# A change to a kernel

A Trainium2 kernel in raw Bass. Each change is traced through the code before it is run; then its result is given, and at the end why.

## The kernel

This version passes the check below. Parts that the changes do not touch are left out, as marked.

~~~python
from contextlib import ExitStack
import numpy as np
import concourse.bass as bass
from concourse import mybir
ALU = mybir.AluOpType
ACT = mybir.ActivationFunctionType
F32 = mybir.dt.float32
BF16 = mybir.dt.bfloat16
I32 = mybir.dt.int32
U8 = mybir.dt.uint8
AX_X = mybir.AxisListType.X
P = 128
B, S, D, E = 64, 64, 256, 128
G = 8
GROUPS = B // G
T = G * S
PAIRS = G // 2
DT = D // P
# ... lines 19 to 26 left out
NEG = -3.3e38
EPS_RMS, EPS_LN = 1e-6, 1e-5
GAINS = ["L0_norm_w", "L0_b_gate", "L1_ln_q_g", "L1_ln_q_b", "L1_ln_ff_g", "L1_ln_ff_b",
         "L2_ln_in_w", "L2_ln_post_cross_w", "L2_ln_post_attn_w",
         "L3_ln_in_w", "L3_ln_post_cross_w", "L3_ln_post_attn_w"]
def projection_order():
    uses = [("in", "x", 0), ("in", "x", 1), ("in", "ctx"), ("mem", 0), ("mem", 1), ("memN", 0), ("memN", 1),
            ("gate", 0), ("gate", 1), ("norm", 0)]
    uses += [("mean", 1), ("norm", 1)]
    for j in range(JT):
        uses += [("l1k", j), ("l1v", j), ("l1q", j)]
    uses += [("mean", 2), ("norm", 2)] + [("l1h", j) for j in range(L1_FF // P)]
# ... lines 39 to 47 stand in the diff
    uses += [("out", 0), ("out", 1)]
    return {key: n for n, key in enumerate(uses)}
PROJ = projection_order()
L1_U = 1
def SELF_U(layer):
    return 1 + JT + 16 * (layer - 2)
def CROSS_U(layer):
    return SELF_U(layer) + 8
def xattn_kernel(nc, a, out):
    ctx = ExitStack()
    def sb(name, shape, dt=F32):
        return ctx.enter_context(nc.sbuf_tensor(name, shape, dt))
    def pb(name):
        return ctx.enter_context(nc.psum_tensor(name, [P, T], F32))
# ... lines 62 to 65 left out
    def turn_sem(name):
        s = sem(name)
        sems.append(s)
        return s
# ... lines 70 to 76 left out
    w_qkv, w_dense, w_cq, w_ckv, w_cdense, w_g, w_u, w_down = ({} for _ in range(8))
    for n in (2, 3):
        w_cq[n] = sb(f"w{n}_cq", [P, DT, E])
        w_ckv[n] = sb(f"w{n}_ckv", [P, 2 * E])
        w_cdense[n] = sb(f"w{n}_cdense", [P, D])
        for e in "lv":
            w_qkv[n, e] = sb(f"w{n}_{e}_qkv", [P, DT, 3 * D])
            w_dense[n, e] = sb(f"w{n}_{e}_dense", [P, DT, D])
            w_g[n, e] = sb(f"w{n}_{e}_gate", [P, DT, FF])
# ... lines 86 to 98 stand in the diff
    xT = sb("xT", [P, DT, T])
    ctxT = sb("ctxT", [P, T])
    xn = sb("xn", [P, DT, T])
# ... lines 102 to 114 stand in the diff
    def part(at, *shape):
        n = int(np.prod(shape))
# ... lines 117 to 134 left out
    kbd = part(A_K, 2, 2, 8 * S)
    v_self = part(A_VS, G, 8, 32)
    v_cross = part(A_VC, 2, 2, 8, 32)
    qk = part(A_QK, 4, T)
# ... lines 139 to 146 left out
    o_bank = pb("o_bank")
    acc = [pb("acc0"), pb("acc1")]
    s_const = sem("s_const")
    s_setup = sem("s_setup")
# ... lines 151 to 157 left out
    scores_ready = turn_sem("scores_ready")
    maxed = turn_sem("maxed")
    shifted = turn_sem("shifted")
    exped = turn_sem("exped")
    summed = turn_sem("summed")
    rcp_ready = turn_sem("rcp_ready")
    probs_ready = turn_sem("probs_ready")
    pt_full = turn_sem("pt_full")
    pt_ready = turn_sem("pt_ready")
    pv_done = turn_sem("pv_done")
    o_taken = turn_sem("o_taken")
# ... lines 169 to 172 left out
    bias_ready = turn_sem("bias_ready")
# ... lines 174 to 182 left out
    res_done = turn_sem("res_done")
    centred = turn_sem("centred")
    sq_ready = turn_sem("sq_ready")
# ... lines 186 to 192 stand in the diff
    l1_q_ready = turn_sem("l1_q_ready")
# ... lines 194 to 197 left out
    qk_ready = turn_sem("qk_ready")
    cosined = turn_sem("cosined")
# ... lines 200 to 206 stand in the diff
    silu_ready = turn_sem("silu_ready")
# ... lines 208 to 216 left out
    def fill(pe, key):
        n = PROJ[key]
        if n >= 2:
            pe.wait_ge(proj_free[n % 2], n // 2)
        return proj_bank[n % 2]
    def full(key):
        return proj_full[PROJ[key] % 2]
    def free(key):
        return proj_free[PROJ[key] % 2]
    def wait_full(eng, key):
        n = PROJ[key]
        eng.wait_ge(proj_full[n % 2], n // 2 + 1)
        return proj_bank[n % 2]
    def gain(name, m):
# ... lines 231 to 250 stand in the diff
            q.dma_start(Ebuf[0:S, 2, S:S + 1], a["c_index"]).then_inc(s_const, 16)
            q.dma_start(Ebuf[0:2, 2, 128:256], a["c_parity"]).then_inc(s_const, 16)
            q.dma_start(gate_scalars[:, 0:1], a["L1_attn_gate"].rearrange("(o n) -> o n", o=1).broadcast_to([P, 1])).then_inc(s_const, 16)
# ... lines 254 to 280 left out
                    load_w(w_down[n, e][0:FR, FT - 1, :], down[(FT - 1) * P:FF, :], n)
# ... lines 282 to 293 stand in the diff
            nc.vector.tensor_scalar(wrap, pos, 0.0, float(S), ALU.is_lt, ALU.mult).then_inc(s_table, 1)
            dve.wait_ge(s_table, 2)
            nc.vector.tensor_tensor(pos, pos, wrap, ALU.add).then_inc(s_table, 1)
# ... lines 297 to 305 left out
        def _(pe):
            pe.wait_ge(s_table, 5)
            for n in range(2):
                last = nc.tensor.matmul(proj_bank[0][:, n * S:(n + 1) * S], Ebuf[0:S, 1, n * P:(n + 1) * P],
                                        Ebuf[0:S, 2, 384:384 + S], start=True, stop=True)
# ... lines 311 to 321 stand in the diff
            def _(q):
                q.wait_ge(pv_done, SELF_U(3) + 8)
# ... lines 324 to 328 left out
            @block.tensor
# ... lines 330 to 336 stand in the diff
                        last = nc.tensor.transpose(pt_bank[:, c * P:(c + 1) * P], Ebuf[:, u % 3, c * P:(c + 1) * P], ident[:, :])
# ... lines 338 to 407 left out
                for j in range(JT + 2):
# ... lines 409 to 424 left out
                    if j < JT:
                        u = L1_U + j
                        pe.wait_ge(shifted, u - 1)
                        pe.wait_ge(l1_k_ready, j + 1)
# ... lines 429 to 435 stand in the diff
                                last = mm(sc[64 * r:64 * r + 64, p * P:(p + 1) * P], l1_q[:, j % 2, n * S:(n + 1) * S],
                                          l1_kbd[:, j % 2, n, :], start=False, stop=True, skip_group_check=True)
                        last.then_inc(scores_ready, 1)
# ... lines 439 to 461 left out
                for j in range(NF + 1):
# ... lines 463 to 469 left out
                    if j >= 1:
# ... lines 471 to 474 left out
                        for m in range(DT):
# ... lines 476 to 486 stand in the diff
                            last = mm(by_batch(b[0:rows, :])[:, :, LATE:S], w_v[k], by_batch(src_v[k])[:, :, LATE:S],
                                      start=False, stop=(k == len(w_v) - 1), skip_group_check=True)
                    return last
                def layer(n, every):
                    li = n - 2
# ... lines 492 to 506 stand in the diff
                            p = 2 * i + c
                            for k, (e, src) in enumerate((e, src) for e, src in (("l", xn), ("v", xv)) for _ in range(DT)):
# ... lines 509 to 528 stand in the diff
                    def self_pv(i):
                        u, t, p = SELF_U(n) + i, i // PAIRS, i % PAIRS
                        pe.wait_ge(pt_ready, u + 1)
                        pe.wait_ge(o_taken, u)
                        for c in range(4):
# ... lines 534 to 549 stand in the diff
                                [w_dense[n, "v"][:, k, m * P:(m + 1) * P] for k in range(DT)],
                                [xn[:, k, :] for k in range(DT)], [xv[:, k, :] for k in range(DT)], every
                                ).then_inc(full(("dense", n, m)), 1)
# ... lines 553 to 574 stand in the diff
                    def cross_pv(i):
                        u, p, r8 = CROSS_U(n) + i, i // 2, i % 2
                        pe.wait_ge(pt_ready, u + 1)
                        pe.wait_ge(o_taken, u)
                        pe.wait_ge(vc_ready, 4 * li + p + 1)
                        for r in range(2):
                            for c in range(4):
# ... lines 582 to 587 stand in the diff
                        if i < 8:
# ... lines 589 to 593 left out
                    pe.wait_ge(o_taken, CROSS_U(n) + 8)
                    for m in range(DT):
                        b = fill(pe, ("cdense", n, m))
# ... lines 597 to 604 stand in the diff
                            for key, w in (("g", w_g), ("u", w_u)):
# ... lines 606 to 613 stand in the diff
                            pe.wait_ge(hl_ready, FT * li + t + 1)
                            pe.wait_ge(hv_ready, FT * li + t + 1)
# ... lines 616 to 644 left out
            def _(act):
                A = nc.scalar.activation
# ... lines 647 to 651 left out
                def pt_copy(u, cols):
# ... lines 653 to 655 left out
                    A(PT[:, u % 2, 0:cols], pt_bank[:, 0:cols], ACT.Copy).then_inc(pt_ready, 1)
                def squares(src, ready, count):
# ... lines 658 to 668 stand in the diff
                    act.wait_ge(xT_loaded, m + 1)
                    act.sem_inc(free(("in", "x", m)), 1)
# ... lines 671 to 681 left out
                act.wait_ge(pv_done, 1)
                for m in range(DT):
# ... lines 684 to 689 stand in the diff
                    A(xn[:, m, :], b[:, :], ACT.Sigmoid, bias=gain("L0_b_gate", m)).then_inc(gate_ready, 1)
# ... lines 691 to 699 stand in the diff
                        b = wait_full(act, ("l1k", j))
# ... lines 701 to 713 left out
                    if j >= 1:
                        pt_copy(L1_U + j - 1, T)
# ... lines 716 to 722 stand in the diff
                        act.wait_ge(w2_done, j - 2)
                    A(l1_hid[:, j % 3, :], b[:, :], ACT.Gelu).then_inc(hid_ready, 1)
                    act.wait_ge(hid_ready, j + 1)
                    act.sem_inc(free(("l1h", j)), 1)
# ... lines 727 to 733 stand in the diff
                        act.wait_ge(qk_ready, 4 * li + i + 1)
                        act.sem_inc(free(("qk", n, i)), 1)
                    act.wait_ge(v_zeroed, 1)
                    for i in range(2):
                        b = wait_full(act, ("v", n, i))
                        for r in range(2):
                            for e in range(2):
                                src = b[64 * r:64 * r + 64, :].rearrange("p (c h e d) -> p c h e d", c=2, h=8, e=2)[:, :, :, e, :]
                                dst = v_self[64 * e:64 * e + 64, 4 * i + r:4 * i + r + 3:2, :, 16 * e:16 * e + 16]
# ... lines 743 to 751 left out
                    b = wait_full(act, ("ck", n))
                    A(qk[:, 1, :], b[:, :], ACT.Copy).then_inc(ck_ready, 1)
# ... lines 754 to 771 stand in the diff
                        last.then_inc(vc_ready, 1)
                    cross_values(0)
# ... lines 774 to 789 stand in the diff
                        if j >= 2:
                            act.wait_ge(hv_ready, FT * li + j - 1)
# ... lines 792 to 799 left out
            def _(dve):
                V = nc.vector
                def groups(v, g):
                    return v.rearrange("p (g s) -> p g s", s=S)
                def shift_unit(u, g):
# ... lines 805 to 812 left out
                    V.tensor_tensor(groups(Ebuf[:, u % 3, 0:g * S], g), sc,
# ... lines 814 to 826 stand in the diff
                def plain_norm(n, name, dst, ready):
                    dve.wait_ge(rstd_ready, n + 1)
                    for m in range(DT):
# ... lines 830 to 836 stand in the diff
                V.tensor_tensor(by_batch(is_v[:, :])[:, :, 0:S - 1], same[:, :, 0:S - 1], same[:, :, 1:S], ALU.mult).then_inc(mask_step, 1)
# ... lines 838 to 904 left out
                dve.wait_ge(res_done, 6)
# ... lines 906 to 929 stand in the diff
                        u, t, p = SELF_U(n) + i, i // PAIRS, i % PAIRS
# ... lines 931 to 954 stand in the diff
                        residual(("dense", n, m), m)
                        dve.wait_ge(res_done, 6 * li + 6 + m + 1)
                        dve.sem_inc(free(("dense", n, m)), 1)
                    plain_norm(3 * n - 2, f"L{n}_ln_post_cross_w", xn, xn_ready)
                    def cross_keys(p):
                        if p == 0:
# ... lines 961 to 988 stand in the diff
                        dve.wait_ge(silu_ready, FT * li + j + 1)
                        V.tensor_tensor(silu_g[0:rows, j % 2, :], silu_g[0:rows, j % 2, :], b[0:rows, :], ALU.mult).then_inc(h_ready, 1)
# ... lines 991 to 998 left out
            def _(pool):
                G_ = nc.gpsimd
                def prob_unit(u, g):
# ... lines 1002 to 1031 stand in the diff
                        if j >= 2:
                            pool.wait_ge(down_done, FT * li + j - 1)
# ... lines 1034 to 1040 left out
def kernel(**inputs):
# ... lines 1042 to 1044 left out
    rows = {"x": np.asarray(inputs["x"]).reshape(B * S, D), "ctx": np.asarray(inputs["ctx_1024"]).reshape(B * S, E),
# ... lines 1046 to 1054 left out
    for j in range(P):
        turn[j + half if j % HD < half else j - half, j] = -1.0 if j % HD < half else 1.0
# ... lines 1057 to 1062 stand in the diff
    rows["c_cos_sin"] = np.concatenate([np.cos(angle), np.sin(angle)], 1).astype(np.float32)
# ... lines 1064 to 1073 left out
~~~

## The check

Each version is built for the chip and then run in the instruction-level simulator with its race detector on. The run must end, and the outputs must be finite and agree with the reference within bounds. A version can fail by a data race, a semaphore race, a deadlock, NaN or inf, wrong values, a read of memory that it has not written, or a refusal by the build. The simulator fills memory that was never written with NaN and refuses most reads of bytes that still belong to an earlier tile.

## Change 1, to the kernel above

~~~diff
--- before.py
+++ after.py
@@ -39,9 +39,9 @@
     for layer in (2, 3):
         n = 3 * layer - 3
         uses += [("norm", n)]
-        uses += [("qk", layer, i) for i in range(4)] + [("v", layer, i) for i in range(2)]
-        uses += [("rot", layer, i) for i in range(4)] + [("dense", layer, m) for m in range(DT)]
-        uses += [("ck", layer), ("norm", n + 1), ("cq", layer), ("cv", layer)]
+        uses += [("qk", layer, i) for i in range(4)] + [("rot", layer, i) for i in range(4)]
+        uses += [("v", layer, i) for i in range(2)] + [("dense", layer, m) for m in range(DT)]
+        uses += [("ck", layer), ("norm", n + 1), ("cv", layer), ("cq", layer)]
         uses += [("cdense", layer, m) for m in range(DT)] + [("norm", n + 2)]
         for j in range(FT):
             uses += [("g", layer, j), ("u", layer, j)]
@@ -86,13 +86,17 @@
             w_u[n, e] = sb(f"w{n}_{e}_up", [P, DT, FF])
             w_down[n, e] = sb(f"w{n}_{e}_down", [P, FT, D])
     gains = sb("gains", [P, len(GAINS), DT])
-    gate_scalars = sb("gate_scalars", [P, 2])
-    eps = sb("eps", [P, 2])
+    small = sb("small", [P, 8])
+    gate_scalars = small[:, 0:2]
+    norm_consts = small[:, 4:7]
+    warm = small[:, 7:8]
     ident = sb("ident", [P, P])
     rotate = sb("rotate", [P, P])
     ones = sb("ones", [P, P])
     cos_sin = sb("cos_sin", [P, 2, S])
-    head_rows = sb("head_rows", [P, 2, 8])
+    head_rows = sb("head_rows", [P, 2, 8], BF16)
+    self_sum = sb("self_sum", [P, 32])
+    cross_sum = sb("cross_sum", [P, 48])
     ident_bf = sb("ident_bf", [P, P], BF16)
     causal_bf = sb("causal_bf", [P, S], BF16)
     parity_bf = sb("parity_bf", [2, P], BF16)
@@ -102,13 +106,15 @@
     xv = sb("xv", [P, DT, T])
     is_v = sb("is_v", [P, T], BF16)
     is_l = sb("is_l", [P, T], BF16)
-    early = sb("early", [P, 2])
-    media_raw = sb("media_raw", [2, PAIRS, S], U8)
-    media_bias = sb("media_bias", [2, PAIRS, S], BF16)
+    early = small[:, 2:4]
+    media = sb("media", [P, PAIRS * S // 2])
+    media_bias = media[0:2, :].bitcast(BF16).rearrange("p (a s) -> p a s", s=S)
+    media_words = media[64:66, 0:PAIRS * S // 4].bitcast(I32)
+    media_raw = media[64:66, 0:PAIRS * S // 4].bitcast(U8).rearrange("p (a s) -> p a s", s=S)
     Ebuf = sb("Ebuf", [P, 3, T])
     PT = sb("PT", [P, 2, T])
     row_max = sb("row_max", [P, 2, 8])
-    row_sum = sb("row_sum", [P, 2, 8])
+    row_sum = sb("row_sum", [P, 8])
     row_rcp = sb("row_rcp", [P, 3, 8])
     arena = sb("arena", [P, 7168])
     A_K, A_VS, A_VC, A_QK = 0, 2048, 4096, 5120
@@ -186,7 +192,12 @@
     ln_step = turn_sem("ln_step")
     rstd_ready = turn_sem("rstd_ready")
     norm_step = turn_sem("norm_step")
-    rstd_v_ready = turn_sem("rstd_v_ready")
+    mean_sq_ready = turn_sem("mean_sq_ready")
+    pre_step = turn_sem("pre_step")
+    inverted = turn_sem("inverted")
+    att_split = turn_sem("att_split")
+    att_ready = turn_sem("att_ready")
+    cv_ready = turn_sem("cv_ready")
     xn_ready = turn_sem("xn_ready")
     xv_ready = turn_sem("xv_ready")
     l1_k_ready = turn_sem("l1_k_ready")
@@ -200,7 +211,7 @@
     sined = turn_sem("sined")
     roped = turn_sem("roped")
     v_ready = turn_sem("v_ready")
-    kbd_ready = turn_sem("kbd_ready")
+    kbd_ready = [turn_sem(f"kbd{r}_ready") for r in range(2)]
     cq_ready = turn_sem("cq_ready")
     ck_ready = turn_sem("ck_ready")
     vc_ready = turn_sem("vc_ready")
@@ -231,20 +242,26 @@
         return gains[:, GAINS.index(name), m:m + 1]
     def by_batch(v):
         return v.rearrange("p (b s) -> p b s", s=S)
+    def key_blocks(kind, tile, p, r, slot):
+        return (kbd[:, slot, r, :].rearrange("p (h s) -> p h s", h=8),
+                qk[:, tile, p * P + r * S:p * P + (r + 1) * S].unsqueeze(1).broadcast_to([P, 8, S]),
+                head_rows[:, kind, :].unsqueeze(2).broadcast_to([P, 8, S]))
     def load_group(q, i, done):
         rows = a["x"].rearrange("(g t p) d -> g p t d", g=GROUPS, p=P)[i]
         q.dma_start(x_raw, rows).then_inc(done, 16)
         rows = a["ctx"].rearrange("(g t p) d -> g p t d", g=GROUPS, p=P)[i]
         q.dma_start(ctx_raw, rows).then_inc(done, 16)
         q.dma_start(tt_raw, a["types"].rearrange("(g o t) -> g o t", g=GROUPS, o=1)[i].broadcast_to([P, T])).then_inc(done, 16)
-        q.dma_start(media_raw[:, :, :].bitcast(I32), a["media_mask"].rearrange("(g b r) s -> g r b s", g=GROUPS, r=2)[i]).then_inc(done, 16)
+        q.dma_start(media_words.rearrange("p (a s) -> p a s", a=PAIRS), a["media_mask"].rearrange("(g b r) s -> g r b s", g=GROUPS, r=2)[i]).then_inc(done, 16)
     with nc.Block() as block:
         @block.sync
         def _(q):
             load_group(q, 0, s_first)
             q.dma_start(ident[:, :], a["c_ident"]).then_inc(s_const, 16)
             q.dma_start(rotate[:, :], a["c_rotate"]).then_inc(s_const, 16)
-            q.dma_start(head_rows[:, :, :], a["c_head_rows"]).then_inc(s_const, 16)
+            q.dma_start(Ebuf[:, 0, 64:80], a["c_head_rows"]).then_inc(s_const, 16)
+            q.dma_start(self_sum[:, :], a["c_self_sum"]).then_inc(s_const, 16)
+            q.dma_start(cross_sum[:, :], a["c_cross_sum"]).then_inc(s_const, 16)
             q.dma_start(Ebuf[:, 0, 0:S], a["c_causal"]).then_inc(s_const, 16)
             q.dma_start(Ebuf[0:S, 1, 0:2 * P], a["c_cos_sin"]).then_inc(s_const, 16)
             q.dma_start(Ebuf[0:S, 2, 0:S].bitcast(I32), a["positions"].broadcast_to([S, S])).then_inc(s_const, 16)
@@ -282,12 +299,14 @@
         @block.vector
         def _(dve):
             nc.vector.memset(ones[:, :], 1.0).then_inc(s_setup, 1)
-            nc.vector.memset(eps[:, 0:1], EPS_RMS).then_inc(s_setup, 1)
-            nc.vector.memset(eps[:, 1:2], EPS_LN).then_inc(s_setup, 1)
-            dve.wait_ge(s_const, 16 * (10 + len(GAINS)))
+            nc.vector.memset(norm_consts[:, 0:1], EPS_RMS).then_inc(s_setup, 1)
+            nc.vector.memset(norm_consts[:, 1:2], EPS_LN).then_inc(s_setup, 1)
+            nc.vector.memset(norm_consts[:, 2:3], -0.5).then_inc(s_setup, 1)
+            dve.wait_ge(s_const, 16 * (12 + len(GAINS)))
             nc.vector.tensor_copy(ident_bf[:, :], ident[:, :]).then_inc(s_setup, 1)
             nc.vector.tensor_copy(causal_bf[:, :], Ebuf[:, 0, 0:S]).then_inc(s_setup, 1)
             nc.vector.tensor_copy(parity_bf[:, :], Ebuf[0:2, 2, 128:256]).then_inc(s_setup, 1)
+            nc.vector.tensor_copy(head_rows[:, :, :], Ebuf[:, 0, 64:80].rearrange("p (a h) -> p a h", a=2)).then_inc(s_setup, 1)
             pos, wrap, hot = Ebuf[0:S, 2, 256:256 + S], Ebuf[0:S, 2, 320:320 + S], Ebuf[0:S, 2, 384:384 + S]
             nc.vector.tensor_copy(pos, Ebuf[0:S, 2, 0:S].bitcast(I32)).then_inc(s_table, 1)
             dve.wait_ge(s_table, 1)
@@ -311,11 +330,11 @@
             last.then_inc(s_table, 1)
         @block.scalar
         def _(act):
-            act.wait_ge(s_const, 16 * (10 + len(GAINS)))
+            act.wait_ge(s_const, 16 * (12 + len(GAINS)))
             nc.scalar.activation(gate_scalars[:, :], gate_scalars[:, :], ACT.Tanh).then_inc(s_setup, 1)
         @block.gpsimd
         def _(pool):
-            pool.wait_ge(s_setup, 7)
+            pool.wait_ge(s_setup, 9)
     with nc.Fori(0, GROUPS) as turn:
         with nc.Block() as block:
             @block.sync
@@ -330,7 +349,10 @@
             def _(pe):
                 mm = nc.tensor.matmul
                 def transposes_unit(u, cols):
-                    pe.wait_ge(probs_ready, u + 1)
+                    if u < SELF_U(2):
+                        pe.wait_ge(probs_ready, u + 1)
+                    else:
+                        pe.wait_ge(exped, u + 1)
                     if u >= 1:
                         pe.wait_ge(pt_ready, u)
                     for c in range(cols // P):
@@ -429,7 +451,7 @@
                         pe.wait_ge(l1_q_ready, j + 1)
                         sc = score_bank[u % 2]
                         mm(sc[:, :].rearrange("p (b h s) -> p b h s", b=PAIRS, h=2), parity_bf[:, :],
-                           media_bias[:, :, :].unsqueeze(2).broadcast_to([2, PAIRS, 2, S]), start=True, stop=True)
+                           media_bias.unsqueeze(2).broadcast_to([2, PAIRS, 2, S]), start=True, stop=True)
                         for p in range(PAIRS):
                             for r in range(2):
                                 n = 2 * p + r
@@ -476,11 +498,14 @@
                             last = mm(acc[m][:, :], w_2[:, t, m * P:(m + 1) * P], l1_hid[:, t % 3, :],
                                       start=(t == 0), stop=(t == NF - 1))
                         last.then_inc(w2_done, 1)
-                def experts(b, rows, w_l, w_v, src_l, src_v, every, last_stop=True):
-                    k_rows = P
+                def experts(b, rows, w_l, w_v, src_l, src_v, every, need=None):
                     for k in range(len(w_l)):
+                        if need:
+                            pe.wait_ge(xn_ready, need[0] + k + 1)
                         mm(b[0:rows, :], w_l[k], src_l[k], start=(k == 0), stop=(not every and k == len(w_l) - 1))
                     for k in range(len(w_v)):
+                        if need:
+                            pe.wait_ge(xv_ready, need[1] + k + 1)
                         if every:
                             last = mm(b[0:rows, :], w_v[k], src_v[k], start=False, stop=(k == len(w_v) - 1))
                         else:
@@ -492,15 +517,17 @@
                     pe.wait_ge(w_loaded[n], 16 * (4 + 3 + 8))
                     norm_sums(3 * n - 3, sq_ready, 2 * (3 * n - 3) + 2)
                     xn_base, xv_base = 4 + 6 * li, 4 * li
-                    pe.wait_ge(xn_ready, xn_base + 2)
-                    pe.wait_ge(xv_ready, xv_base + 2)
                     for i in range(4):
                         b = fill(pe, ("qk", n, i))
                         at = (i // 2) * P + (D if i % 2 == 0 else 0)
                         experts(b, P, [w_qkv[n, "l"][:, k, at:at + P] for k in range(DT)],
                                 [w_qkv[n, "v"][:, k, at:at + P] for k in range(DT)],
-                                [xn[:, k, :] for k in range(DT)], [xv[:, k, :] for k in range(DT)], every
-                                ).then_inc(full(("qk", n, i)), 1)
+                                [xn[:, k, :] for k in range(DT)], [xv[:, k, :] for k in range(DT)], every,
+                                (xn_base, xv_base) if i == 0 else None).then_inc(full(("qk", n, i)), 1)
+                    for i in range(4):
+                        b = fill(pe, ("rot", n, i))
+                        pe.wait_ge(qk_ready, 4 * li + i + 1)
+                        mm(b[:, :], rotate[:, :], qk[:, i, :], start=True, stop=True).then_inc(full(("rot", n, i)), 1)
                     for i in range(2):
                         b = fill(pe, ("v", n, i))
                         for c in range(2):
@@ -509,20 +536,16 @@
                                 last = mm(b[:, c * D:(c + 1) * D], src[:, k % DT, p * P:(p + 1) * P],
                                           w_qkv[n, e][:, k % DT, 2 * D:3 * D], start=(k == 0), stop=(k == 3))
                         last.then_inc(full(("v", n, i)), 1)
-                    for i in range(4):
-                        b = fill(pe, ("rot", n, i))
-                        pe.wait_ge(qk_ready, 4 * li + i + 1)
-                        mm(b[:, :], rotate[:, :], qk[:, i, :], start=True, stop=True).then_inc(full(("rot", n, i)), 1)
                     def self_scores(i):
                         u, t, p = SELF_U(n) + i, i // PAIRS, i % PAIRS
                         pe.wait_ge(shifted, u - 1)
                         pe.wait_ge(roped, 4 * li + 2 * t + 2)
-                        pe.wait_ge(kbd_ready, 12 * li + i + 1)
                         sc = score_bank[u % 2]
                         mm(sc[:, :].rearrange("p (h s) -> p h s", h=8), ident_bf[:, :],
                            causal_bf[:, :].unsqueeze(1).broadcast_to([P, 8, S]), start=True, stop=True)
                         for r in range(2):
                             b = 2 * p + r
+                            pe.wait_ge(kbd_ready[r], 12 * li + i + 1)
                             last = mm(sc[64 * r:64 * r + 64, :], qk[:, 2 * t + 1, b * S:(b + 1) * S], kbd[:, i % 2, r, :],
                                       start=False, stop=True, skip_group_check=True)
                         last.then_inc(scores_ready, 1)
@@ -534,16 +557,19 @@
                             for r in range(2):
                                 last = mm(o_bank[32 * c:32 * c + 32, r * S:(r + 1) * S], v_self[:, 2 * p + r, 4 * t + c, :],
                                           PT[:, u % 2, c * P + r * S:c * P + (r + 1) * S], start=True, stop=True)
+                        for c in range(4):
+                            last = mm(o_bank[32 * c:32 * c + 32, P:2 * P], self_sum[:, :], PT[:, u % 2, c * P:(c + 1) * P], start=True, stop=True)
                         last.then_inc(pv_done, 1)
-                    pe.wait_ge(v_ready, 2 * li + 2)
                     for i in range(8 + 3):
                         if i < 8:
                             self_scores(i)
                         if 2 <= i < 10:
                             transposes_unit(SELF_U(n) + i - 2, T)
+                        if i == 3:
+                            pe.wait_ge(v_ready, 2 * li + 2)
                         if i >= 3:
                             self_pv(i - 3)
-                    pe.wait_ge(o_taken, SELF_U(n) + 8)
+                    pe.wait_ge(att_ready, 8 * (li + 1))
                     for m in range(DT):
                         b = fill(pe, ("dense", n, m))
                         experts(b, P, [w_dense[n, "l"][:, k, m * P:(m + 1) * P] for k in range(DT)],
@@ -553,22 +579,22 @@
                     b = fill(pe, ("ck", n))
                     mm(b[:, :], w_ckv[n][:, 0:E], ctxT[:, :], start=True, stop=True).then_inc(full(("ck", n)), 1)
                     norm_sums(3 * n - 2, sq_ready, 2 * (3 * n - 2) + 2)
+                    b = fill(pe, ("cv", n))
+                    for p in range(PAIRS):
+                        last = mm(b[:, p * P:(p + 1) * P], ctxT[:, p * P:(p + 1) * P], w_ckv[n][:, E:2 * E], start=True, stop=True)
+                    last.then_inc(full(("cv", n)), 1)
                     b = fill(pe, ("cq", n))
                     for k in range(DT):
                         pe.wait_ge(xn_ready, xn_base + 3 + k)
                         last = mm(b[:, :], w_cq[n][:, k, :], xn[:, k, :], start=(k == 0), stop=(k == DT - 1))
                     last.then_inc(full(("cq", n)), 1)
-                    b = fill(pe, ("cv", n))
-                    for p in range(PAIRS):
-                        last = mm(b[:, p * P:(p + 1) * P], ctxT[:, p * P:(p + 1) * P], w_ckv[n][:, E:2 * E], start=True, stop=True)
-                    last.then_inc(full(("cv", n)), 1)
                     def cross_scores(i):
                         u, p, r8 = CROSS_U(n) + i, i // 2, i % 2
                         pe.wait_ge(shifted, u - 1)
-                        pe.wait_ge(kbd_ready, 12 * li + 8 + p + 1)
                         sc = score_bank[u % 2]
                         for r in range(2):
                             b = 2 * p + r
+                            pe.wait_ge(kbd_ready[r], 12 * li + 8 + p + 1)
                             last = mm(sc[64 * r:64 * r + 64, :], qk[64 * r8:64 * r8 + 64, 0, b * S:(b + 1) * S],
                                       kbd[64 * r8:64 * r8 + 64, p % 2, r, :], start=True, stop=True)
                         last.then_inc(scores_ready, 1)
@@ -582,6 +608,10 @@
                                 at = 64 * r8 + 32 * (c // 2)
                                 last = mm(o_bank[at:at + 32, r * S:(r + 1) * S], v_cross[:, p % 2, r, 4 * r8 + c, :],
                                           PT[:, u % 2, c * P + r * S:c * P + (r + 1) * S], start=(c % 2 == 0), stop=(c % 2 == 1))
+                        for c in range(4):
+                            at, f = 64 * r8 + 32 * (c // 2), c % 2
+                            last = mm(o_bank[at:at + 32, P:2 * P], cross_sum[:, 16 - 16 * f:48 - 16 * f], PT[:, u % 2, c * P:(c + 1) * P],
+                                      start=(f == 0), stop=(f == 1))
                         last.then_inc(pv_done, 1)
                     pe.wait_ge(cq_ready, li + 1)
                     for i in range(8 + 3):
@@ -597,8 +627,6 @@
                         mm(b[:, :], w_cdense[n][:, m * P:(m + 1) * P], xv[:, 0, :], start=True, stop=True
                            ).then_inc(full(("cdense", n, m)), 1)
                     norm_sums(3 * n - 1, sq_ready, 2 * (3 * n - 1) + 2)
-                    pe.wait_ge(xn_ready, xn_base + 6)
-                    pe.wait_ge(xv_ready, xv_base + 4)
                     for j in range(FT + 1):
                         if j < FT:
                             rows = P if j < FT - 1 else FR
@@ -606,8 +634,8 @@
                                 b = fill(pe, (key, n, j))
                                 experts(b, rows, [w[n, "l"][:, k, j * P:j * P + rows] for k in range(DT)],
                                         [w[n, "v"][:, k, j * P:j * P + rows] for k in range(DT)],
-                                        [xn[:, k, :] for k in range(DT)], [xv[:, k, :] for k in range(DT)], every
-                                        ).then_inc(full((key, n, j)), 1)
+                                        [xn[:, k, :] for k in range(DT)], [xv[:, k, :] for k in range(DT)], every,
+                                        (xn_base + 4, xv_base + 2) if j == 0 and key == "g" else None).then_inc(full((key, n, j)), 1)
                         if j >= 1:
                             t = j - 1
                             rows = P if t < FT - 1 else FR
@@ -658,11 +686,14 @@
                     for m in range(DT):
                         act.wait_ge(ready, count - DT + m + 1)
                         A(Ebuf[:, m, :], src[:, m, :], ACT.Square).then_inc(sq_ready, 1)
-                def rstd(n, which):
+                def mean_square(n):
                     b = wait_full(act, ("norm", n))
-                    A(Ebuf[:, 2, :], b[:, :], ACT.Ln, scale=1.0 / D, bias=eps[:, which:which + 1]).then_inc(free(("norm", n)), 1)
-                    act.wait_ge(free(("norm", n)), PROJ["norm", n] // 2 + 1)
-                    A(Ebuf[:, 2, :], Ebuf[:, 2, :], ACT.Exp, scale=-0.5).then_inc(rstd_ready, 1)
+                    which = 1 if n in (1, 2) else 0
+                    A(Ebuf[:, 2, :], b[:, :], ACT.Identity, scale=1.0 / D, bias=norm_consts[:, which:which + 1]).then_inc(mean_sq_ready, 1)
+                    act.wait_ge(mean_sq_ready, n + 1)
+                    act.sem_inc(free(("norm", n)), 1)
+                def load_table(function):
+                    A(warm[:, :], ones[:, 0:1], function)
                 for m in range(DT):
                     b = wait_full(act, ("in", "x", m))
                     A(xT[:, m, :], b[:, :], ACT.Copy).then_inc(xT_loaded, 1)
@@ -684,6 +715,7 @@
                     A(xv[:, m, :], acc[m][:, :], ACT.Copy).then_inc(l0_ctx_ready, 1)
                 act.wait_ge(l0_ctx_ready, 2)
                 act.sem_inc(acc_free, 1)
+                load_table(ACT.Sigmoid)
                 act.sem_inc(o_taken, 1)
                 for m in range(DT):
                     b = wait_full(act, ("gate", m))
@@ -691,9 +723,10 @@
                     act.wait_ge(gate_ready, m + 1)
                     act.sem_inc(free(("gate", m)), 1)
                 squares(xT, gated, 4)
-                rstd(0, 0)
+                mean_square(0)
                 squares(xn, centred, 2)
-                rstd(1, 1)
+                load_table(ACT.Exp)
+                mean_square(1)
                 act.wait_ge(kbd_zeroed, 1)
                 for j in range(JT + 1):
                     if j < JT:
@@ -716,7 +749,8 @@
                     if j < JT:
                         exp_unit(L1_U + j, T, L1_HD ** -0.5)
                 squares(xn, centred, 4)
-                rstd(2, 1)
+                load_table(ACT.Gelu)
+                mean_square(2)
                 for j in range(L1_FF // P):
                     b = wait_full(act, ("l1h", j))
                     if j >= 3:
@@ -727,7 +761,8 @@
                 for n in (2, 3):
                     li = n - 2
                     squares(xT, res_done, 6 * n - 6)
-                    rstd(3 * n - 3, 0)
+                    load_table(ACT.Exp)
+                    mean_square(3 * n - 3)
                     for i in range(4):
                         b = wait_full(act, ("qk", n, i))
                         A(qk[:, i, :], b[:, :], ACT.Copy).then_inc(qk_ready, 1)
@@ -754,18 +789,21 @@
                     act.wait_ge(ck_ready, li + 1)
                     act.sem_inc(free(("ck", n)), 1)
                     squares(xT, res_done, 6 * n - 4)
-                    rstd(3 * n - 2, 0)
+                    mean_square(3 * n - 2)
+                    b = wait_full(act, ("cv", n))
+                    A(qk[:, 2, :], b[:, :], ACT.Copy).then_inc(cv_ready, 1)
+                    act.wait_ge(cv_ready, li + 1)
+                    act.sem_inc(free(("cv", n)), 1)
                     b = wait_full(act, ("cq", n))
                     A(qk[:, 0, :], b[:, :], ACT.Copy).then_inc(cq_ready, 1)
                     act.wait_ge(cq_ready, li + 1)
                     act.sem_inc(free(("cq", n)), 1)
-                    b = wait_full(act, ("cv", n))
                     def cross_values(p):
                         if p >= 2:
                             act.wait_ge(pv_done, CROSS_U(n) + 2 * p - 2)
                         for r in range(2):
                             for e in range(2):
-                                src = b[64 * r:64 * r + 64, p * P:(p + 1) * P].rearrange("p (h f e d) -> p h f e d", h=4, f=2, e=2)[:, :, :, e, :]
+                                src = qk[64 * r:64 * r + 64, 2, p * P:(p + 1) * P].rearrange("p (h f e d) -> p h f e d", h=4, f=2, e=2)[:, :, :, e, :]
                                 dst = v_cross[64 * e:64 * e + 64, p % 2, r, :, :].rearrange("p (h f) c -> p h f c", f=2)
                                 for f in range(2):
                                     last = A(dst[:, :, f, 16 * f + 8 * e:16 * f + 8 * e + 8], src[:, :, f, :], ACT.Copy)
@@ -774,16 +812,15 @@
                     for i in range(8 + 2):
                         if i < 8:
                             exp_unit(CROSS_U(n) + i, T, CHD ** -0.5)
-                            if i % 2 == 1 and i // 2 + 1 < PAIRS and i // 2 + 1 < 2:
-                                cross_values(i // 2 + 1)
+                        if i == 1:
+                            cross_values(1)
                         if i >= 2:
                             pt_copy(CROSS_U(n) + i - 2, T)
-                            if i % 2 == 1 and 2 <= i // 2 + 0 < PAIRS:
-                                cross_values(i // 2)
-                    act.wait_ge(vc_ready, 4 * li + 4)
-                    act.sem_inc(free(("cv", n)), 1)
+                        if i in (5, 7):
+                            cross_values((i - 1) // 2)
                     squares(xT, res_done, 6 * n - 2)
-                    rstd(3 * n - 1, 0)
+                    load_table(ACT.Silu)
+                    mean_square(3 * n - 1)
                     for j in range(FT):
                         rows = P if j < FT - 1 else FR
                         b = wait_full(act, ("g", n, j))
@@ -814,13 +851,13 @@
                                     row_max[:, u % 2, 0:g].unsqueeze(2).broadcast_to([P, g, S]), ALU.subtract).then_inc(shifted, 1)
                 def sum_unit(u, g):
                     dve.wait_ge(exped, u + 1)
-                    if u >= 2:
-                        dve.wait_ge(rcp_ready, u - 1)
-                    V.reduce_sum(row_sum[:, u % 2, 0:g], groups(Ebuf[:, u % 3, 0:g * S], g), AX_X).then_inc(summed, 1)
+                    if u >= 1:
+                        dve.wait_ge(rcp_ready, u)
+                    V.reduce_sum(row_sum[:, 0:g], groups(Ebuf[:, u % 3, 0:g * S], g), AX_X).then_inc(summed, 1)
                     dve.wait_ge(summed, u + 1)
                     if u >= 3:
                         dve.wait_ge(probs_ready, u - 2)
-                    V.reciprocal(row_rcp[:, u % 3, 0:g], row_sum[:, u % 2, 0:g]).then_inc(rcp_ready, 1)
+                    V.reciprocal(row_rcp[:, u % 3, 0:g], row_sum[:, 0:g]).then_inc(rcp_ready, 1)
                 def residual(key, m):
                     b = wait_full(dve, key)
                     V.tensor_tensor(xT[:, m, :], b[:, :], xT[:, m, :], ALU.add).then_inc(res_done, 1)
@@ -830,7 +867,7 @@
                         V.scalar_tensor_tensor(out=dst[:, m, :], in0=xT[:, m, :], scalar=gain(name, m), in1=Ebuf[:, 2, :],
                                                op0=ALU.mult, op1=ALU.mult).then_inc(ready, 1)
                 V.tensor_scalar(Ebuf[:, 0, :], tt_raw, 1.0, None, ALU.is_equal).then_inc(mask_step, 1)
-                V.tensor_scalar(media_bias[:, :, :], media_raw[:, :, :], -NEG, NEG, ALU.mult, ALU.add).then_inc(bias_ready, 1)
+                V.tensor_scalar(media_bias, media_raw, -NEG, NEG, ALU.mult, ALU.add).then_inc(bias_ready, 1)
                 V.memset(by_batch(is_v[:, :])[:, :, S - 1:S], 0.0).then_inc(mask_step, 1)
                 dve.wait_ge(mask_step, 2)
                 same = by_batch(Ebuf[:, 0, :])
@@ -906,24 +943,30 @@
                 dve.sem_inc(acc_free, 1)
                 for n in (2, 3):
                     li = n - 2
-                    def masked_norm(nn, name):
+                    def masked_norm(nn, name, q):
+                        dve.wait_ge(res_done, 2 * nn)
+                        for dst, mask in ((xn, is_l), (xv, is_v)):
+                            for m in range(DT):
+                                V.scalar_tensor_tensor(out=dst[:, m, :], in0=xT[:, m, :], scalar=gain(name, m), in1=mask[:, :],
+                                                       op0=ALU.mult, op1=ALU.mult).then_inc(pre_step, 1)
                         dve.wait_ge(rstd_ready, nn + 1)
-                        V.tensor_tensor(Ebuf[:, 0, :], Ebuf[:, 2, :], is_l[:, :], ALU.mult).then_inc(norm_step, 1)
-                        dve.wait_ge(norm_step, 4 + 2 * li + (nn - 3 * n + 3) // 2 + 1)
-                        for m in range(DT):
-                            V.scalar_tensor_tensor(out=xn[:, m, :], in0=xT[:, m, :], scalar=gain(name, m), in1=Ebuf[:, 0, :],
-                                                   op0=ALU.mult, op1=ALU.mult).then_inc(xn_ready, 1)
-                        dve.wait_ge(rstd_v_ready, 2 * li + (nn - 3 * n + 3) // 2 + 1)
-                        for m in range(DT):
-                            V.scalar_tensor_tensor(out=xv[:, m, :], in0=xT[:, m, :], scalar=gain(name, m), in1=Ebuf[:, 1, :],
-                                                   op0=ALU.mult, op1=ALU.mult).then_inc(xv_ready, 1)
-                    masked_norm(3 * n - 3, f"L{n}_ln_in_w")
-                    for i in range(4):
+                        for e, (dst, ready) in enumerate(((xn, xn_ready), (xv, xv_ready))):
+                            for m in range(DT):
+                                dve.wait_ge(pre_step, 4 * q + 2 * e + m + 1)
+                                V.tensor_tensor(dst[:, m, :], dst[:, m, :], Ebuf[:, 2, :], ALU.mult).then_inc(ready, 1)
+                    masked_norm(3 * n - 3, f"L{n}_ln_in_w", 2 * li)
+                    def rope_sin(i):
                         b = wait_full(dve, ("rot", n, i))
+                        if i >= 2:
+                            dve.wait_ge(roped, 4 * li + i - 1)
                         V.tensor_tensor(by_batch(PT[:, i % 2, :]), by_batch(b[:, :]),
                                         cos_sin[:, 1, :].unsqueeze(1).broadcast_to([P, G, S]), ALU.mult).then_inc(sined, 1)
                         dve.wait_ge(sined, 4 * li + i + 1)
                         dve.sem_inc(free(("rot", n, i)), 1)
+                    rope_sin(0)
+                    for i in range(4):
+                        if i + 1 < 4:
+                            rope_sin(i + 1)
                         dve.wait_ge(cosined, 4 * li + i + 1)
                         V.tensor_tensor(qk[:, i, :], qk[:, i, :], PT[:, i % 2, :], ALU.add).then_inc(roped, 1)
                     def self_keys(i):
@@ -931,24 +974,20 @@
                         dve.wait_ge(roped, 4 * li + 2 * t + 1)
                         if i >= 2:
                             dve.wait_ge(scores_ready, u - 1)
-                        src = by_batch(qk[:, 2 * t, p * P:(p + 1) * P]).unsqueeze(2).broadcast_to([P, 2, 8, S])
-                        rows = head_rows[:, 0, :].unsqueeze(1).unsqueeze(3).broadcast_to([P, 2, 8, S])
-                        V.tensor_tensor(kbd[:, i % 2, :, :].rearrange("p r (h s) -> p r h s", h=8), src, rows, ALU.mult).then_inc(kbd_ready, 1)
+                        V.tensor_tensor(*key_blocks(0, 2 * t, p, 0, i % 2), ALU.mult).then_inc(kbd_ready[0], 1)
                     def self_take(i):
                         u, t, p = SELF_U(n) + i, i // PAIRS, i % PAIRS
                         dve.wait_ge(pv_done, u + 1)
                         at = slice(p * P, (p + 1) * P)
-                        V.tensor_tensor(xn[:, t, at], o_bank[:, 0:P], is_l[:, at], ALU.mult)
-                        V.tensor_tensor(xv[:, t, at], o_bank[:, 0:P], is_v[:, at], ALU.mult).then_inc(o_taken, 1)
+                        V.reciprocal(xn[:, t, at], o_bank[:, P:2 * P]).then_inc(inverted, 1)
+                        dve.wait_ge(inverted, 16 * li + i + 1)
+                        V.tensor_tensor(xn[:, t, at], xn[:, t, at], o_bank[:, 0:P], ALU.mult).then_inc(o_taken, 1)
                     self_keys(0)
-                    dve.wait_ge(v_ready, 2 * li + 2)
                     for i in range(8 + 3):
                         if i + 1 < 8:
                             self_keys(i + 1)
                         if i < 8:
                             shift_unit(SELF_U(n) + i, 8)
-                        if 1 <= i < 9:
-                            sum_unit(SELF_U(n) + i - 1, 8)
                         if i >= 3:
                             self_take(i - 3)
                     for m in range(DT):
@@ -961,28 +1000,28 @@
                             dve.wait_ge(ck_ready, li + 1)
                         if p >= 2:
                             dve.wait_ge(scores_ready, CROSS_U(n) + 2 * p - 2)
-                        src = by_batch(qk[:, 1, p * P:(p + 1) * P]).unsqueeze(2).broadcast_to([P, 2, 8, S])
-                        rows = head_rows[:, 1, :].unsqueeze(1).unsqueeze(3).broadcast_to([P, 2, 8, S])
-                        V.tensor_tensor(kbd[:, p % 2, :, :].rearrange("p r (h s) -> p r h s", h=8), src, rows, ALU.mult).then_inc(kbd_ready, 1)
+                        V.tensor_tensor(*key_blocks(1, 1, p, 0, p % 2), ALU.mult).then_inc(kbd_ready[0], 1)
                     def cross_take(i):
                         u, p, r8 = CROSS_U(n) + i, i // 2, i % 2
                         dve.wait_ge(pv_done, u + 1)
-                        V.tensor_copy(xv[64 * r8:64 * r8 + 64, 0, p * P:(p + 1) * P], o_bank[64 * r8:64 * r8 + 64, 0:P]).then_inc(o_taken, 1)
+                        rows = slice(64 * r8, 64 * r8 + 64)
+                        v = xv[rows, 0, p * P:(p + 1) * P]
+                        V.reciprocal(v, o_bank[rows, P:2 * P]).then_inc(inverted, 1)
+                        dve.wait_ge(inverted, 16 * li + 8 + i + 1)
+                        V.tensor_tensor(v, v, o_bank[rows, 0:P], ALU.mult).then_inc(o_taken, 1)
                     cross_keys(0)
                     for i in range(8 + 3):
                         if i % 2 == 0 and i // 2 + 1 < PAIRS:
                             cross_keys(i // 2 + 1)
                         if i < 8:
                             shift_unit(CROSS_U(n) + i, 8)
-                        if 1 <= i < 9:
-                            sum_unit(CROSS_U(n) + i - 1, 8)
                         if i >= 3:
                             cross_take(i - 3)
                     for m in range(DT):
                         residual(("cdense", n, m), m)
                         dve.wait_ge(res_done, 6 * li + 8 + m + 1)
                         dve.sem_inc(free(("cdense", n, m)), 1)
-                    masked_norm(3 * n - 1, f"L{n}_ln_post_attn_w")
+                    masked_norm(3 * n - 1, f"L{n}_ln_post_attn_w", 2 * li + 1)
                     for j in range(FT):
                         rows = P if j < FT - 1 else FR
                         b = wait_full(dve, ("u", n, j))
@@ -1002,30 +1041,54 @@
                     pool.wait_ge(rcp_ready, u + 1)
                     v = Ebuf[:, u % 3, 0:g * S].rearrange("p (g s) -> p g s", s=S)
                     G_.tensor_tensor(v, v, row_rcp[:, u % 3, 0:g].unsqueeze(2).broadcast_to([P, g, S]), ALU.mult).then_inc(probs_ready, 1)
+                def rstd(n):
+                    pool.wait_ge(mean_sq_ready, n + 1)
+                    G_.tensor_tensor(Ebuf[:, 2, :], Ebuf[:, 2, :], norm_consts[:, 2:3].broadcast_to([P, T]), ALU.pow).then_inc(rstd_ready, 1)
                 G_.memset(arena[:, A_K:A_K + 2048], 0.0).then_inc(kbd_zeroed, 1)
                 prob_unit(0, PAIRS)
                 pool.wait_ge(pv_done, 1)
                 G_.memset(arena[:, A_QK:A_QK + 2048], 0.0).then_inc(vbd_zeroed, 1)
+                rstd(0)
+                rstd(1)
                 for j in range(JT):
                     prob_unit(L1_U + j, 8)
                 pool.wait_ge(wo_done, JT)
                 G_.memset(arena[:, A_VS:A_VS + 3072], 0.0).then_inc(v_zeroed, 1)
+                rstd(2)
                 pool.wait_ge(masks_ready, 1)
                 for n in (2, 3):
                     li = n - 2
-                    def late_rstd(nn):
-                        pool.wait_ge(rstd_ready, nn + 1)
-                        G_.tensor_tensor(Ebuf[:, 1, :], Ebuf[:, 2, :], is_v[:, :], ALU.mult).then_inc(rstd_v_ready, 1)
-                    late_rstd(3 * n - 3)
+                    rstd(3 * n - 3)
                     for i in range(4):
                         pool.wait_ge(full(("rot", n, i)), PROJ["rot", n, i] // 2 + 1)
                         v = by_batch(qk[:, i, :])
                         G_.tensor_tensor(v, v, cos_sin[:, 0, :].unsqueeze(1).broadcast_to([P, G, S]), ALU.mult).then_inc(cosined, 1)
-                    for i in range(8):
-                        prob_unit(SELF_U(n) + i, 8)
-                    for i in range(8):
-                        prob_unit(CROSS_U(n) + i, 8)
-                    late_rstd(3 * n - 1)
+                    for i in range(8 + 3):
+                        if i < 8:
+                            t, p = i // PAIRS, i % PAIRS
+                            pool.wait_ge(roped, 4 * li + 2 * t + 1)
+                            if i >= 2:
+                                pool.wait_ge(scores_ready, SELF_U(n) + i - 1)
+                            G_.tensor_tensor(*key_blocks(0, 2 * t, p, 1, i % 2), ALU.mult).then_inc(kbd_ready[1], 1)
+                        if i >= 3:
+                            k = i - 3
+                            t, at = k // PAIRS, slice(k % PAIRS * P, (k % PAIRS + 1) * P)
+                            pool.wait_ge(o_taken, SELF_U(n) + k + 1)
+                            G_.tensor_tensor(xv[:, t, at], xn[:, t, at], is_v[:, at], ALU.mult).then_inc(att_split, 1)
+                            pool.wait_ge(att_split, 8 * li + k + 1)
+                            G_.tensor_tensor(xn[:, t, at], xn[:, t, at], is_l[:, at], ALU.mult).then_inc(att_ready, 1)
+                    def cross_keys(p):
+                        if p == 0:
+                            pool.wait_ge(ck_ready, li + 1)
+                        if p >= 2:
+                            pool.wait_ge(scores_ready, CROSS_U(n) + 2 * p - 2)
+                        G_.tensor_tensor(*key_blocks(1, 1, p, 1, p % 2), ALU.mult).then_inc(kbd_ready[1], 1)
+                    cross_keys(0)
+                    cross_keys(1)
+                    rstd(3 * n - 2)
+                    for p in range(2, PAIRS):
+                        cross_keys(p)
+                    rstd(3 * n - 1)
                     for j in range(FT):
                         rows = P if j < FT - 1 else FR
                         pool.wait_ge(h_ready, FT * li + j + 1)
@@ -1057,6 +1120,8 @@
     rows["c_rotate"] = turn
     lane = np.arange(P)
     rows["c_head_rows"] = np.stack([lane[:, None] // HD == np.arange(8), (lane[:, None] % 64) // CHD == np.arange(8)], 1).astype(np.float32)
+    rows["c_self_sum"] = (np.arange(32)[None, :] // 16 == lane[:, None] // 64).astype(np.float32)
+    rows["c_cross_sum"] = (np.arange(48)[None, :] // 8 == 2 + lane[:, None] // 64).astype(np.float32)
     rows["c_causal"] = np.where(np.arange(S)[None, :] <= (lane % S)[:, None], 0.0, NEG).astype(np.float32)
     inv = (1.0 / np.float32(10000.0) ** (np.arange(0, HD, 2, dtype=np.float32) / np.float32(HD))).astype(np.float32)
     angle = np.outer(np.arange(S, dtype=np.float32), inv)[:, (lane % HD) % half]
~~~

### Trace

1. The hunks, in order.
- Projection order: rot before v, cv before cq; the second swap changes the parity of the cv and cq uses of `proj_bank`.
- Tiles: `small` [P,8] carries `gate_scalars`, `early`, `norm_consts`, `warm`; `head_rows` becomes BF16; `self_sum`, `cross_sum` are new; `media` merges bias and raw mask; `row_sum` loses a slot.
- Semaphores: `mean_sq_ready`, `pre_step`, `inverted`, `att_split`, `att_ready`, `cv_ready`, a pair `kbd_ready`; `rstd_v_ready` goes.
- Setup: two more DMAs, two more DVE increments.
- PE: transposes on `exped`, sum matmuls into `o_bank[:, P:2P]`, waits moved.
- ACT: `mean_square`, `load_table`, cv copied to `qk[:, 2]`.
- DVE: pre-scaled `masked_norm`, pipelined rope, half the keys, normalising takes.
- Pool: `rstd` by `pow`, half the keys, the expert split. Host: two constants.

2. Setup counts. The sync queue gains `c_self_sum` and `c_cross_sum`, so 10 becomes 12. `s_setup` was 7 (ones, two eps, three copies, Tanh); with the -0.5 memset and the `head_rows` copy it is 9, as Pool waits. `Ebuf[:, 0, 64:80]` lies beside causal columns 0:64, and the other staging is in slots 1 and 2. Columns of `small` are 0:2, 2:4, 4:7, 7:8, all disjoint.

3. Is the head-rows DMA legal? The destination is [128,16]; the host array is stacked to [128,2,8]. Element counts and order agree. Whether the DRAM tensor has three dims, and whether the builder demands equal shapes, lies in left-out lines and builder behaviour. This stays an open risk, not a finding.

4. Media. `media` is 128 fp32, 512 bytes per partition. The bias at partitions 0-1 is 256 BF16, shaped [2,4,64]. The words at 64-65 are 64 int32, DMA shape [2,4,16]; as U8 they are 256 bytes, [2,4,64]. Different partitions never overlap. The bias still starts at partition 0, matching `parity_bf`.

5. Space: the small tiles lose 256 bytes for media, 32 for `head_rows`, 32 for `row_sum`, and gain 320 for sums and about 8 for `small`: roughly +8 bytes. The total cannot be formed.

6. Projection banks. PE fills qk0-3, rot0-3, v0-1, dense, ck, norm, cv, cq, the new list's order. Can rot starve v? v0 needs rot2 freed; `rope_sin(2)` waits `roped` 1, which needs `cosined` 1, which Pool gives after `full(rot 0)`. DVE issues `rope_sin(1)` before the first add. `rope_sin(3)` waits `roped` 2, exactly the add that read PT slot 1. ACT sits waiting on v and blocks nobody in rope.

7. `mean_square(n)`: n runs 0..8 in ACT order, and `mean_sq_ready` n+1 is met by that increment alone. Bank release follows its own wait. Pool's `rstd` order is 0,1, L1 units, 2, then 3,4,5 and 6,7,8. Is rstd(4) stuck behind keys? `cross_keys(0)` waits `ck_ready`, which ACT gives before the squares of that norm; `cross_keys(1)` has no further wait. `cross_keys(2)`, needing cross scores, follows the rstd. No cycle.
`ALU.pow` runs in SBUF only, with a step-0 [P,1] second operand. The Trainium skill bars GpSimd from PSUM, and no PSUM operand is here; it does not list `pow`.

8. `masked_norm`: res_done 2*nn gives 6, 10, 12, 16; residual totals before them are 6, 6+4, 6+6, 12+4. The early writes to xn and xv: are old readers done? At nn=5, cq consumed xn and both cdense matmuls, which read `xv[:, 0]`, completed before the residuals that res_done 10 counts. At nn=6, g and u matmuls precede the down results. `pre_step` thresholds for q=0 are 1,2,3,4 and for q=1 are 5..8, matching the issue order xn0, xn1, xv0, xv1. PE's per-k waits are 4+6li+k+1 and 4li+k+1, then +4 and +2 for g. All match.

9. Key blocks. Each half gets 8+4 increments per layer, hence 12li. Pool at i=2 waits `scores_ready` SELF_U+1, meaning unit 0 finished; at i=7, SELF_U+6, unit 5. Slot reuse is covered. Cross p=2 waits CROSS_U+2, units 0 and 1. PE waits for each r separately.

10. Can Pool's loop deadlock? At i=3 it writes key 3, then waits `o_taken` for unit 0. PE needs key 3 for scores 3, then transposes unit 1 and runs `self_pv(0)`; DVE shifts unit 3 and takes unit 0; Pool then proceeds to key 4. At i=10, only take 7 remains. The cycle is open because key i precedes split i-3.

11. Removed normalisation. Units from SELF_U(2) no longer use `rcp_ready` or `probs_ready`; their remaining printed waits, in `sum_unit`, `prob_unit` and `transposes_unit`, run only for lower units. The Ebuf reuse wait in `shift_unit` is left out; nothing printed there is changed.

12. Self sums. PT chunk c holds two heads of 64 keys in partitions. `self_sum` sends lane//64 = e to columns 16e..16e+15, the same rows as the v layout. Columns P:2P do not touch 0:P. Does start=True spoil earlier results? The Trainium skill's PSUM page says it clears bits, not data, and every self group is one matmul. `pv_done` rides on the last sum.

13. Cross sums. For f=0 the slice 16:48 gives column j//8 == e; for f=1, 0:32 gives j//8 == 2+e. That fits `16 * f + 8 * e`. The chain is c=0 start, c=1 stop in one quadrant, with no other group between; c=2,3 use the next quadrant. The row maximum contributes exp(0)=1, so no denominator is zero.

14. Takes. The reciprocal is followed by `inverted` 16li+i+1 (cross +8) before the in-place multiply. `o_taken` sits on the second read of o_bank, and PE waits for it before writing. Pool forms xv, waits `att_split`, then masks xn; dense waits `att_ready` 8(li+1). Each product has one PSUM operand.

15. cv in `qk[:, 2]`. Its self-key readers finished before dense, and ACT gets there after the dense residual. ACT waits `cv_ready` before `cross_values`. Could the next group's prefetch land there? Placement of `x_raw` and its companions is left out. The `cross_values` calls at i=1, 5, 7 are the former trips; p=2 waits `pv_done` CROSS_U+2.

16. `load_table` writes `warm` without an increment. Between two such writes ACT waits on later ACT increments (`gate_ready`, `mean_sq_ready`), and the skill describes ScalarE as strict FIFO. Nobody reads `warm`.

17. Weighing: no printed line yields a race, a cycle or wrong arithmetic. The riskiest new access is Pool's split of xn beside DVE's takes, closed by `pool.wait_ge(o_taken, SELF_U(n) + k + 1)` and `att_ready`. Residual doubt rests on the head-rows DMA shape, the tight space and the unseen prefetch placement. The forecast is a pass.

Verdict before the run: it passes the check (chance of passing: 66 in 100).

### Result

The version passed the check.

## Why change 1 passed

A near version failed with a data race:

~~~text
RaceCondition: Serialization hazard (Pool instruction with Q7 core 4 writing SBUF partitions 64-79 then Pool instruction with Q7 core 0 writing SBUF partitions 64-79): the earlier instruction is Pool instruction #52 and engine Pool is only synchronized with Pool instructions through #49 when the current instruction issues; two Q7 cores both reading, or both writing, the same 16 SBUF partitions at the same time can corrupt data and hang the Pool engine (seen on trn2 hardware). Make the Pool engine wait for the earlier instruction's completion before it issues the current one.
Earlier instruction:
[cut]
~~~

From that version to this one:

~~~diff
--- before.py
+++ after.py
@@ -799,9 +799,24 @@
                     act.wait_ge(cq_ready, li + 1)
                     act.sem_inc(free(("cq", n)), 1)
+                    def cross_values(p):
+                        if p >= 2:
+                            act.wait_ge(pv_done, CROSS_U(n) + 2 * p - 2)
+                        for r in range(2):
+                            for e in range(2):
+                                src = qk[64 * r:64 * r + 64, 2, p * P:(p + 1) * P].rearrange("p (h f e d) -> p h f e d", h=4, f=2, e=2)[:, :, :, e, :]
+                                dst = v_cross[64 * e:64 * e + 64, p % 2, r, :, :].rearrange("p (h f) c -> p h f c", f=2)
+                                for f in range(2):
+                                    last = A(dst[:, :, f, 16 * f + 8 * e:16 * f + 8 * e + 8], src[:, :, f, :], ACT.Copy)
+                        last.then_inc(vc_ready, 1)
+                    cross_values(0)
                     for i in range(8 + 2):
                         if i < 8:
                             exp_unit(CROSS_U(n) + i, T, CHD ** -0.5)
+                        if i == 1:
+                            cross_values(1)
                         if i >= 2:
                             pt_copy(CROSS_U(n) + i - 2, T)
+                        if i in (5, 7):
+                            cross_values((i - 1) // 2)
                     squares(xT, res_done, 6 * n - 2)
                     load_table(ACT.Silu)
@@ -1069,24 +1084,9 @@
                             pool.wait_ge(scores_ready, CROSS_U(n) + 2 * p - 2)
                         G_.tensor_tensor(*key_blocks(1, 1, p, 1, p % 2), ALU.mult).then_inc(kbd_ready[1], 1)
-                    def cross_values(p):
-                        if p == 0:
-                            pool.wait_ge(cv_ready, li + 1)
-                        if p >= 2:
-                            pool.wait_ge(pv_done, CROSS_U(n) + 2 * p - 2)
-                        for r in range(2):
-                            for e in range(2):
-                                src = qk[64 * r:64 * r + 64, 2, p * P:(p + 1) * P].rearrange("p (h f e d) -> p h f e d", h=4, f=2, e=2)[:, :, :, e, :]
-                                dst = v_cross[64 * e:64 * e + 64, p % 2, r, :, :].rearrange("p (h f) c -> p h f c", f=2)
-                                for f in range(2):
-                                    last = G_.tensor_copy(dst[:, :, f, 16 * f + 8 * e:16 * f + 8 * e + 8], src[:, :, f, :])
-                        last.then_inc(vc_ready, 1)
                     cross_keys(0)
                     cross_keys(1)
                     rstd(3 * n - 2)
-                    cross_values(0)
-                    cross_values(1)
                     for p in range(2, PAIRS):
                         cross_keys(p)
-                        cross_values(p)
                     rstd(3 * n - 1)
                     for j in range(FT):
~~~

The place that could most easily have broken is Pool: consecutive instructions there do not hold one Q7 core back for another, as the Trainium skill's GPSIMD page states. The message adds the deciding rule: two cores both writing the same 16 partitions need a wait between them. Cores count from an operand's start partition.

The near version made Pool place the cross values with `last = G_.tensor_copy(...)` into `v_cross[64 * e:64 * e + 64, ...]`. With `e` = 1 that copy starts at partition 64, so core 0 writes 64-79. A full-width Pool instruction such as `rstd(3 * n - 2)` or `cross_keys(1)` has core 4 writing those partitions. The message's numbers fit `rstd(3 * n - 2)` followed by an `e` = 1 copy: `ck_ready` comes after dense, which waits for the last `att_ready` product (#49), and then come `cross_keys(0)`, `cross_keys(1)` and that `rstd` (#50 to #52). The only wait between, `pool.wait_ge(cv_ready, li + 1)`, follows an ACT copy that needs `mean_sq_ready`, not `rstd_ready`, so it orders nothing after that `rstd`.

Here the line is `last = A(dst[:, :, f, 16 * f + 8 * e:16 * f + 8 * e + 8], src[:, :, f, :], ACT.Copy)`: ScalarE does the half-height writes. The printed changed Pool instructions, `key_blocks`, the `att_split` pair and `rstd`, all start at partition 0, so each core keeps its own 16 partitions.

The trace in hindsight. The forecast was right. Steps 6 to 10 and 12 to 14 carried it; recounted, the `res_done` targets 6, 10, 12, 16, the key counts 12 per half and the `cross_sum` slices hold.

The trace missed the risk shown by the near version: step 7 tests Pool for PSUM operands and step 17 ranks the `xn` split, but no step asks which Q7 core writes which partitions. Steps 9 and 15 note the keys on Pool and the values on ACT without using that.

The pass settles, for the checker, step 3's DMA shape, step 5's space and step 7's `pow`. Steps 11 and 15 rested on left-out lines, the `shift_unit` wait and the `x_raw` placement; the run showed no fault there. Behaviour on a chip: not run.

To carry over. When work is moved to Pool, list each operand's start partition: if a half-height write starting at 64 follows a full-width write, different Q7 cores write the same partitions, so look for a wait from which the earlier instruction's completion follows, or an explicit drain.
